# Sharing the coefficient rotation of the third head group between the scalar and vector engines in the prologue

A Trainium2 kernel in raw Bass, reviewed for correctness before it was run.

## The reference

~~~python
import numpy as np
import jax
import jax.numpy as jnp
def _softmax(x, axis=-1):
    return jax.nn.softmax(x, axis=axis)
def _gelu(x):
    return jax.nn.gelu(x, approximate=True)
def _silu(x):
    return jax.nn.silu(x)
def _sigmoid(x):
    return jax.nn.sigmoid(x)
def _layernorm(x, axis=-1, eps=1e-05):
    m = jnp.mean(x, axis=axis, keepdims=True)
    v = jnp.var(x, axis=axis, keepdims=True)
    return (x - m) / jnp.sqrt(v + eps)
def _scatter_add(tgt, idx, src, axis=0):
    return tgt.at[idx].add(src)
def _segment_sum(src, seg, n):
    return jax.ops.segment_sum(src, seg, n)
kernel_name = 'mk_cond_resid_d2_seqx_r4_0ec575'
def setup_inputs(seed: int=0):
    np.random.seed(seed)
    _w = jnp.asarray
    def _rec_inputs():
        import jax
        import jax.numpy as jnp
        _rk = jax.random.key(seed)
        x = -0.0003929 + 0.9999 * jax.random.normal(jax.random.fold_in(_rk, 1), (64, 64, 1024), jnp.float32)
        _lenS = 64 - jax.random.randint(jax.random.fold_in(_rk, 7), (64,), 0, max(1, 64 // 4) + 1, jnp.int32)
        _lenS2 = 64 - jax.random.randint(jax.random.fold_in(_rk, 8), (64,), 0, max(1, 64 // 4) + 1, jnp.int32)
        itok_B_8_3872 = jax.random.randint(jax.random.fold_in(_rk, 11), (64,), 8, 3873, jnp.int32)
        itok_B_0_7 = jax.random.randint(jax.random.fold_in(_rk, 12), (64,), 0, 8, jnp.int32)
        return (x, itok_B_8_3872, itok_B_0_7)
    x, itok_B_8_3872, itok_B_0_7 = _rec_inputs()
    def _L0_cond_setup():
        import math
        import jax, jax.numpy as jnp
        import numpy as np
        H, N, B, L = (64, 64, 16, 1024)
        DT_MIN, DT_MAX = (0.001, 0.1)
        def _get_kernel(log_dt, C, log_A_real, A_imag, length):
            Cc = C[..., 0] + 1j * C[..., 1]
            dt = jnp.exp(log_dt)
            A = -jnp.exp(log_A_real) + 1j * A_imag
            dtA = A * dt[:, None]
            P = dtA[:, :, None] * jnp.arange(length, dtype=jnp.float32)
            Cs = Cc * (jnp.exp(dtA) - 1.0) / A
            K = 2.0 * jnp.einsum('hn,hnl->hl', Cs, jnp.exp(P)).real
            return K
        key = jax.random.key(seed)
        ks = jax.random.split(key, 6)
        u = jax.random.normal(ks[0], (B, H, L), dtype=jnp.float32)
        length = jax.random.randint(ks[1], (B,), 0, L)
        log_dt = jax.random.uniform(ks[2], (H,), dtype=jnp.float32) * (math.log(DT_MAX) - math.log(DT_MIN)) + math.log(DT_MIN)
        C = jax.random.normal(ks[3], (H, N, 2), dtype=jnp.float32)
        log_A_real = jnp.log(0.5 * jnp.ones((H, N), dtype=jnp.float32))
        A_imag = math.pi * jnp.broadcast_to(jnp.arange(N, dtype=jnp.float32), (H, N))
        D = jax.random.normal(ks[4], (H,), dtype=jnp.float32)
        return {'u': u, 'length': length, 'log_dt': log_dt, 'C': C, 'log_A_real': log_A_real, 'A_imag': A_imag, 'D': D}
    _L0_cond_all = _L0_cond_setup()
    _L0_cond_in = {k: v for k, v in _L0_cond_all.items() if k in ('log_dt', 'C', 'log_A_real', 'A_imag', 'D')}
    del _L0_cond_all
    def _L1_cond_setup():
        import jax, jax.numpy as jnp
        import numpy as np
        TOP_K = 2
        LANG_BIAS = 5.0
        SCALING = 32.0 / 16.0
        LANGUAGE_PAD_ID = -1
        key = jax.random.key(seed)
        ks = jax.random.split(key, 6)
        B, T, D, O, E, R = (4, 512, 1024, 1024, 8, 16)
        x = jax.random.normal(ks[0], (B, T, D), dtype=jnp.float32)
        language_ids = jax.random.randint(ks[1], (B,), 0, E).astype(jnp.int64)
        W = jax.random.normal(ks[2], (O, D), dtype=jnp.float32) * (1.0 / np.sqrt(D))
        Wr = jax.random.normal(ks[3], (E, D), dtype=jnp.float32) * (1.0 / np.sqrt(D))
        A = jax.random.normal(ks[4], (E, R, D), dtype=jnp.float32) * (1.0 / np.sqrt(D))
        Bm = jax.random.normal(ks[5], (O, R), dtype=jnp.float32) * 0.0
        Bm = jnp.broadcast_to(Bm, (E, O, R)) + jax.random.normal(ks[5], (E, O, R), dtype=jnp.float32) * 0.02
        return {'x': x, 'language_ids': language_ids, 'W': W, 'Wr': Wr, 'A': A, 'B': Bm}
    _L1_cond_all = _L1_cond_setup()
    _L1_cond_in = {k: v for k, v in _L1_cond_all.items() if k in ('W', 'Wr', 'A', 'B')}
    del _L1_cond_all
    return {'x': x, 'itok_B_8_3872': itok_B_8_3872, 'itok_B_0_7': itok_B_0_7, 'L0_cond_log_dt': _L0_cond_in['log_dt'], 'L0_cond_C': _L0_cond_in['C'], 'L0_cond_log_A_real': _L0_cond_in['log_A_real'], 'L0_cond_A_imag': _L0_cond_in['A_imag'], 'L0_cond_D': _L0_cond_in['D'], 'L1_cond_W': _L1_cond_in['W'], 'L1_cond_Wr': _L1_cond_in['Wr'], 'L1_cond_A': _L1_cond_in['A'], 'L1_cond_B': _L1_cond_in['B']}
def reference(x, itok_B_8_3872, itok_B_0_7, L0_cond_log_dt, L0_cond_C, L0_cond_log_A_real, L0_cond_A_imag, L0_cond_D, L1_cond_W, L1_cond_Wr, L1_cond_A, L1_cond_B):
    import jax
    import jax.numpy as jnp
    def _L0_cond_ref(u, length, log_dt, C, log_A_real, A_imag, D):
        import math
        import jax, jax.numpy as jnp
        import numpy as np
        H, N, B, L = (64, 64, 16, 1024)
        DT_MIN, DT_MAX = (0.001, 0.1)
        def _get_kernel(log_dt, C, log_A_real, A_imag, length):
            Cc = C[..., 0] + 1j * C[..., 1]
            dt = jnp.exp(log_dt)
            A = -jnp.exp(log_A_real) + 1j * A_imag
            dtA = A * dt[:, None]
            P = dtA[:, :, None] * jnp.arange(length, dtype=jnp.float32)
            Cs = Cc * (jnp.exp(dtA) - 1.0) / A
            K = 2.0 * jnp.einsum('hn,hnl->hl', Cs, jnp.exp(P)).real
            return K
        Bq, Hq, Lq = u.shape
        mask = (jnp.arange(Lq) < length[:, None]).astype(u.dtype)
        u_m = u * mask[:, None, :]
        kernel = _get_kernel(log_dt, C, log_A_real, A_imag, Lq)
        n = 2 * Lq
        k_f = jnp.fft.rfft(kernel, n=n)
        u_f = jnp.fft.rfft(u_m, n=n)
        y = jnp.fft.irfft(u_f * k_f, n=n)[..., :Lq]
        y = y + u_m * D[:, None]
        return y * mask[:, None, :]
    def _L1_cond_ref(x, language_ids, W, Wr, A, B):
        import jax, jax.numpy as jnp
        import numpy as np
        TOP_K = 2
        LANG_BIAS = 5.0
        SCALING = 32.0 / 16.0
        LANGUAGE_PAD_ID = -1
        base = jnp.einsum('btd,od->bto', x, W)
        E = Wr.shape[0]
        logits = jnp.einsum('btd,ed->bte', x.astype(jnp.float32), Wr.astype(jnp.float32))
        expert_targets = language_ids
        valid = expert_targets >= 0
        tgt = jnp.where(valid, expert_targets, 0)
        bias = jax.nn.one_hot(tgt, E, dtype=logits.dtype) * LANG_BIAS
        bias = jnp.where(valid[:, None], bias, 0.0)
        logits = logits + bias[:, None, :]
        topw, topi = jax.lax.top_k(logits, TOP_K)
        weights = jax.nn.softmax(topw, axis=-1)
        gates = jnp.sum(jax.nn.one_hot(topi, E, dtype=weights.dtype) * weights[..., None], axis=-2)
        gates = gates.astype(x.dtype)
        h = jnp.einsum('btd,erd->bter', x, A)
        lora_out = jnp.einsum('bter,bte,eor->bto', h, gates, B)
        return base + SCALING * lora_out
    x = x + _L0_cond_ref(x, itok_B_8_3872, L0_cond_log_dt, L0_cond_C, L0_cond_log_A_real, L0_cond_A_imag, L0_cond_D)
    x = x + _L1_cond_ref(x, itok_B_0_7, L1_cond_W, L1_cond_Wr, L1_cond_A, L1_cond_B)
    return x
_drawn_inputs = setup_inputs
def setup_inputs(seed=0):
    import zlib
    import numpy as np
    out = dict(_drawn_inputs(seed))
    spreads = {'L0_cond_log_A_real': (-0.6931471824645996, 0.2)}
    factors = {}
    for name, (base, spread) in spreads.items():
        noise = np.random.default_rng([zlib.crc32(name.encode()), seed]).standard_normal(out[name].shape)
        drawn = base * np.exp(spread * noise) if base else spread * noise
        out[name] = jnp.asarray(drawn.astype(out[name].dtype))
    for name, factor in factors.items():
        out[name] = (out[name] * factor).astype(out[name].dtype)
    return out
~~~

## The kernel before

This version passed the check below.

Parts that the change does not touch are left out, as marked.

~~~python
import math
from contextlib import ExitStack
from functools import partial
import concourse.bass as bass
from concourse import mybir
F32 = mybir.dt.float32
F32R = mybir.dt.float32r
I32 = mybir.dt.int32
U32 = mybir.dt.uint32
ALU = mybir.AluOpType
ACT = mybir.ActivationFunctionType
P = 128
SEQS, HEADS, LEN = 64, 64, 1024
MODES = 64
CH = LEN // P
PAIRS = HEADS // 2
EXPERTS, RANK = 8, 16
ER = EXPERTS * RANK
LANG_BIAS, SCALING = 5.0, 2.0
WCOLS = LEN + ER + EXPERTS
BANKS = [(0, 384), (384, 768), (768, WCOLS)]
BANK_ORDER = (2, 0, 1)
GATE = BANKS[2]
H0 = LEN - GATE[0]
L0 = H0 + ER
SPAN = P
POWERS = SPAN + 1
CARRIED = CH - 1
EVENS, ODDS = slice(0, CARRIED, 2), slice(1, CARRIED - 1, 2)
KPITCH = 2 * P
DUO = 4
DUOS = HEADS // DUO
SQUARE, HALF = 32, LEN // 2
MAGIC = 1.5 * 2.0 ** 23
LN2_HI, LN2_LO = 0.693359375, -2.12194440054690583e-4
TWO_PI = 6.283185
def cond_resid_kernel(nc, x, lengths, languages, log_dt, C, log_A_real, A_imag, D, W, Wr, A, B, out):
    kpad = nc.dram_tensor("kpad", (PAIRS, KPITCH, 2), F32, kind="Internal").ap()
    z_store = nc.dram_tensor("z_store", (2, P, SPAN), F32, kind="Internal").ap()
    kpad_rows = nc.dram_tensor("kpad_rows", (DUO, KPITCH), F32, kind="Internal").ap()
    with ExitStack() as ctx:
        def sb(name, shape, dt=F32):
            return ctx.enter_context(nc.sbuf_tensor(name, shape, dt))
        def pb(name, shape):
            return ctx.enter_context(nc.psum_tensor(name, shape, F32))
        def sem(name):
            return ctx.enter_context(nc.semaphore(name))
# ... lines 48 to 90 left out
        Z = sb("Z", [P, DUO, POWERS])
# ... lines 92 to 102 left out
        DT_RE, TURNS, CC_RE, CC_IM, A_RE, AA_RE, A_IM, AA_IM = range(8)
# ... lines 104 to 158 left out
        W_, A_, WR_, B_ = range(4)
        TILE = [(A_, in_pm, 0), (W_, in_pc, 6), (W_, in_pm, 7), (WR_, in_pm2, 0), (W_, in_pm, 0), (W_, in_pc, 1),
                (W_, in_pm, 2), (W_, in_pc, 3), (W_, in_px, 4), (B_, in_pc, 0), (W_, in_px, 5)]
        WTILES = len(TILE)
# ... lines 163 to 208 left out
        LOOPS = PAIRS // 2 - 2
        START = 16
        FIRST_LOADS = (64, 32 + 16 * 8)
        BLOCK_LOADS = 16 * 8
        FIRST_BLOCKED = 4
        ROUTER = 9
        SCAN = 8
        SWAPS = 3
        DT_STEPS = 16
        A_STEPS = 24
        CC_STEPS = 48
        @block.sync
        def _(sp):
# ... lines 222 to 241 left out
            def block_powers(b, m, first=False):
                n = m - FIRST_BLOCKED
                sp.wait_ge(z2_turned, 2 * b + (n + 2))
                if not first:
                    sp.wait_ge(z_blocks_in, 128 * b + 64 * n)
                sp.dma_start(bass.AP(z_store.tensor, 0, [[SPAN, P], [P * SPAN, 2], [1, SPAN]]),
                             Z2[:, 2 * (m % 2):2 * (m % 2) + 2, :]).then_inc(z_stored, 16)
                if first:
                    sp.wait_ge(b_ready, 8)
# ... lines 251 to 286 left out
            sp.dma_start(kpad[:, P:KPITCH, :], zeros[:, :, :]).then_inc(pad_stored, 16)
            sp.dma_start(kpad_rows[:, P:KPITCH], zeros[0:DUO, 0:P // 2, :].rearrange("h k q -> h (k q)")
                         ).then_inc(pad_stored, 16)
            sp.dma_start(d_col[:, :], D.rearrange("(h a) -> h a", a=1)).then_inc(d_in, 16)
# ... lines 291 to 305 left out
            with nc.allow_non_contiguous_dma(reason="four samples"):
                sp.dma_start(bass.AP(kpad_rows.tensor, P, [[KPITCH, DUO], [1, 1]]), k_first[0:DUO, :]
                             ).then_inc(pad_stored, 16)
            store_row(0)
# ... lines 310 to 355 left out
            store_result(LOOPS + 1, 0)
            def store_last(j, heads):
                n = BANK_ORDER[j]
                c0, c1 = BANKS[n][0], min(BANKS[n][1], LEN)
                sp.wait_ge(pm_free, 3 * PAIRS + j + 1)
                for h in heads:
                    sp.dma_start(bass.AP(out.tensor, (HEADS - 2 + h) * LEN + c0, [[HEADS * LEN, SEQS], [1, c1 - c0]]),
                                 result[1][h * SEQS:(h + 1) * SEQS, c0:c1]).then_inc(result_dma[1], 16)
            store_last(0, range(2))
            store_last(1, range(2))
            store_last(2, range(1))
        def scan_scalar(k, j, h, staged):
            if staged:
                n = 2 * (j % 2) + h
                return scan_tab[:, k - A_RE, n:n + 1]
            return tab[:, k, 2 * j + h:2 * j + h + 1]
        def gen_scalar(k, g, h, staged):
            if staged:
                return gen_tab[:, k, h:h + 1]
            return tab[:, k, DUO * g + h:DUO * g + h + 1]
        @block.gpsimd
        def _(pool):
# ... lines 378 to 380 left out
            vec.affine_select(out=ident[:, :], in_=ident[:, :], compare_op=ALU.not_equal, fill=1.0,
                              base=0, pattern=[[-1, P]], channel_multiplier=1).then_inc(ident_ready, 1)
            vec.iota(pos[:, :], [[-1, POWERS]], base=SPAN, channel_multiplier=0,
                     allow_small_or_imprecise_dtypes=True).then_inc(consts, 1)
            vec.iota(sample_no[:, :], [[P, CH]], base=0, channel_multiplier=1,
# ... lines 386 to 400 left out
            vec.tensor_scalar(bias[:, :], expert_no[:, :], lang_f[:, :], LANG_BIAS, ALU.is_equal, ALU.mult
                              ).then_inc(masks, 1)
            def turn_powers(g, heads):
                pool.wait_ge(z_ready, g + 1)
                for h in heads:
                    ins = vec.tensor_scalar(Z2[:, h, :], Z[:, h, 0:SPAN], gen_scalar(CC_RE, g, h, False), None, ALU.mult)
                ins.then_inc(z_swapped, 1)
            def split_obs(b, m):
                i, s = 2 * b + m, m % 2
                pool.wait_ge(z_ready, b + m // 2 + 1)
                if i > 1:
                    pool.wait_ge(conv_done, i - 1)
                vec.tensor_scalar(zo_hi[s][:, :, :], z_back[s], sigma[:, 0:1], None, ALU.mult).then_inc(zhi_ready, 1)
            def turns_of(g):
                pool.wait_ge(prm_ready, 1)
                pool.wait_ge(angle_ready, g)
                for h in range(DUO):
                    ins = vec.tensor_scalar(turn[:, h, :], pos[:, :], gen_scalar(TURNS, g, h, False), phase[:, 0:1],
                                            ALU.mult, ALU.add)
                ins.then_inc(turn_ready, 1)
            def angles(g):
                pool.wait_ge(turn_ready, g + 1)
                pool.wait_ge(z_ready, g)
                vec.tensor_scalar(angle[:, :, :], turn[:, :, :], MAGIC, None, ALU.add).then_inc(angle_step, 1)
                pool.wait_ge(angle_step, 2 * g)
                vec.tensor_scalar(angle[:, :, :], angle[:, :, :], MAGIC, None, ALU.subtract).then_inc(angle_step, 1)
                pool.wait_ge(angle_step, 2 * g + 1)
                vec.tensor_tensor(angle[:, :, :], angle[:, :, :], turn[:, :, :], ALU.subtract).then_inc(angle_ready, 1)
# ... lines 429 to 438 left out
            for n, (out_half, in_half) in enumerate((halves, halves[::-1])):
                vec.tensor_copy(z_swap[out_half, 2:4, :], Z[in_half, 2:4, 0:SPAN]).then_inc(half_swapped, 1)
                pool.wait_ge(half_swapped, n + 1)
            turn_powers(0, (2, 3))
            turns_of(1)
            pool.wait_ge(b_in, 32)
# ... lines 445 to 449 left out
            turns_of(2)
            pool.wait_ge(ct_full, 2)
            turn_powers(1, range(DUO))
            split_obs(0, 2)
            angles(2)
# ... lines 455 to 457 left out
            def stage_gen(g):
                vec.tensor_copy(gen_tab[:, :, :], tab[:, DT_RE:CC_IM + 1, bass.ds(g * DUO, DUO)]
                                ).then_inc(gen_staged, 1)
            def stage_scan(g):
                vec.tensor_copy(scan_tab[:, :, :], tab[:, A_RE:AA_IM + 1, bass.ds(g * DUO, DUO)]
                                ).then_inc(scan_staged, 1)
            def stage_second(g):
                vec.tensor_copy(second_tab[:, :], tab[:, CC_IM, bass.ds(g * DUO + 2, 2)]).then_inc(second_staged, 1)
            pool.wait_ge(scan, SCAN * 2)
            stage_scan(1)
            stage_second(2)
            split_rows(0, 3)
            with pool.Fori(1, LOOPS) as b:
                pool.wait_ge(z2_turned, 2 * b)
                stage_gen(b + 2)
                pool.wait_ge(scan, SCAN * (2 * b + 2))
                stage_scan(b + 1)
                pool.wait_ge(z2_turned, 2 * b + 1)
                stage_second(b + 2)
            pool.wait_ge(scan, SCAN * (2 * LOOPS + 2))
            stage_scan(LOOPS + 1)
        @block.scalar
        def _(act):
            def weight(k):
                act.wait_ge(wt_full, k + 1)
                turned, hi = tile_views(k, w_hi, bt_hi)
                nc.scalar.activation(hi, turned, ACT.Copy).then_inc(whi_ready, 1)
            def copy_parameters(k, n):
                act.wait_ge(prm_full, n)
                nc.scalar.activation(tab[:, k:k + 2, :], par_psum(k).rearrange("p (k h) -> p k h", k=2), ACT.Copy
                                     ).then_inc(prm_ready, 1)
            def turns_of(g, staged, heads=range(DUO)):
                for h in heads:
                    ins = nc.scalar.activation(turn[:, h, :], pos[:, :], ACT.Identity, bias=phase[:, 0:1],
                                               scale=gen_scalar(TURNS, g, h, staged))
                if heads[-1] == DUO - 1:
                    ins.then_inc(turn_ready, 1)
            def magnitudes(g, staged, reused=False, heads=range(DUO)):
                if reused:
                    act.wait_ge(z_ready, g)
                for h in heads:
                    ins = nc.scalar.activation(mag[:, h, :], pos[:, :], ACT.Exp,
                                               scale=gen_scalar(DT_RE, g, h, staged))
                if heads[-1] == DUO - 1:
                    ins.then_inc(mag_ready, 1)
            def waves(g):
                act.wait_ge(angle_ready, g + 1)
                nc.scalar.activation(angle[:, :, :], angle[:, :, :], ACT.Sin, scale=-TWO_PI).then_inc(sin_ready, 1)
            def swap_powers(g, heads=slice(0, DUO)):
                act.wait_ge(z_ready, g + 1)
                for out_half, in_half in (halves, halves[::-1]):
                    ins = nc.scalar.activation(z_swap[out_half, heads, :], Z[in_half, heads, 0:SPAN], ACT.Copy)
                return ins
            def turn_powers(g, staged):
                if staged:
                    act.wait_ge(z_stored, 32 * g + (START - 16 * FIRST_BLOCKED))
                else:
                    act.wait_ge(ct_full, 2 * g)
                for h in range(DUO):
                    ins = nc.scalar.activation(Z2[:, h, :], Z[:, h, 0:SPAN], ACT.Copy, scale=gen_scalar(CC_RE, g, h, staged))
                ins.then_inc(z_swapped, 1)
            def kernel_row(j):
                act.wait_ge(row_full, j + 1)
                nc.scalar.activation(k_row[j][:, :], row_psum[:, j, :], ACT.Copy).then_inc(k_ready, 1)
            def split_rows(b, m, first=False):
                i, s = 2 * b + m, m % 2
                act.wait_ge(px_full, i + 1)
                if not first:
                    act.wait_ge(ylo_ready, i - 1)
                nc.scalar.activation(xt[s][:, :, :], px[:, :, :], ACT.Copy).then_inc(xt_ready, 1)
                if not first:
                    act.wait_ge(conv_done, i - 1)
                nc.scalar.activation(u_hi[s][:, :, :], px[:, :, :], ACT.Copy).then_inc(uhi_ready, 1)
            def split_turned(b, m):
                i, s = 2 * b + m, m % 2
                act.wait_ge(xt_ready, i + 1)
                act.wait_ge(conv_done, i - 1)
                nc.scalar.activation(u_hi[s][:, :, :], xt[s][:, :, :], ACT.Copy).then_inc(uhi_ready, 1)
            def split_toe(b, m, back=toe_back, first=False):
                i, s = 2 * b + m, m % 2
                act.wait_ge(toe_in[s], 16 * (b + m // 2) + 16)
                if not first:
                    act.wait_ge(near_done, i)
                nc.scalar.activation(t_hi[:, :, :], back[s], ACT.Copy).then_inc(thi_ready, 1)
            def split_obs(b, m, first=False):
                i, s = 2 * b + m, m % 2
                act.wait_ge(z_ready, b + m // 2 + 1)
                if not first:
                    act.wait_ge(conv_done, i - 1)
                nc.scalar.activation(zo_hi[s][:, :, :], z_back[s], ACT.Copy, scale=sigma[:, 0:1]
                                     ).then_inc(zhi_ready, 1)
            def split_ctr(b, m):
                act.wait_ge(ct_full, 2 * b + m + 1)
                nc.scalar.activation(c_hi[:, :, :], ct_psum, ACT.Copy).then_inc(chi_ready, 1)
            def split_ct(b, m):
                act.wait_ge(ct_ready, 2 * b + (m - FIRST_BLOCKED + 1))
                nc.scalar.activation(c_hi[:, :, :], ct[:, :, :], ACT.Copy).then_inc(chi_ready, 1)
            def swap_state(i, chunks, source):
                for out_half, in_half in (halves, halves[::-1]):
                    ins = nc.scalar.activation(swapped[out_half, :, chunks, :], source[in_half, :, chunks, :], ACT.Copy)
                return ins
            def copy_states(b, m, first=False):
                i = 2 * b + m
                act.wait_ge(v_full, i + 1)
# ... lines 562 to 587 left out
            def evacuate(b, m, j):
# ... lines 589 to 594 left out
                nc.scalar.activation(result[s][:, c0:c1], pm[:, n, 0:c1 - c0], ACT.Copy).then_inc(pm_free, 1)
            def store(b, m, c0=0, c1=LEN, heads=range(2)):
                i, s = 2 * b + m, m % 2
                act.wait_ge(pm_free, 3 * i + 6)
                for h in heads:
                    act.dma_start(bass.AP(out.tensor, (2 * i + h) * LEN + c0, [[HEADS * LEN, SEQS], [1, c1 - c0]]),
                                  result[s][h * SEQS:(h + 1) * SEQS, c0:c1]).then_inc(result_dma[s], 16)
            act.sem_inc(pm_free, 3)
            act.sem_inc(z2_turned, 1)
            act.sem_inc(z_stored, START)
            for s in range(2):
# ... lines 606 to 614 left out
            for f in range(2):
                nc.scalar.activation(far_mag[:, f, :], tab[:, DT_RE, :], ACT.Exp, scale=float(SPAN << f)
                                     ).then_inc(far_magged, 1)
            act.wait_ge(par_dve, A_STEPS)
# ... lines 619 to 623 left out
            nc.scalar.activation(xt[0][:, :, :], px[:, :, :], ACT.Copy).then_inc(xt_ready, 1)
            copy_parameters(CC_RE, 2)
            swap_powers(0, slice(0, 2)).then_inc(z_half, 1)
            split_ctr(0, 0)
            kernel_row(0)
# ... lines 629 to 640 left out
            split_states(0, 0, first=True)
            weight(2)
            split_ctr(0, 1)
            kernel_row(1)
            weight(3)
            split_y(0, 0)
            split_rows(0, 1, first=True)
            weight(4)
            weight(5)
            waves(1)
            magnitudes(1, False, reused=True)
            copy_states(0, 1)
            split_toe(0, 1, toe_rows_back)
            weight(6)
            swap_odd(0, 1, 0)
            weight(7)
            swap_odd(0, 1, 1)
            weight(8)
            swap_odd(0, 1, 2)
            weight(9)
            split_states(0, 1)
            weight(10)
            swap_powers(1).then_inc(duo_swapped, 1)
            ratios(0, 0)
            split_gated(0, 0)
            split_rows(0, 2)
            split_y(0, 1)
            split_ctr(0, 2)
            evacuate(0, 0, 0)
            evacuate(0, 0, 1)
            waves(2)
            evacuate(0, 0, 2)
            split_turned(0, 3)
            copy_states(0, 2)
            split_ctr(0, 3)
            swap_odd(0, 2, 0)
            nc.scalar.activation(warm[:, :], phase[:, 0:1], ACT.Exp)
            swap_odd(0, 2, 1)
            split_toe(0, 2)
            swap_odd(0, 2, 2)
            magnitudes(2, False, reused=True, heads=range(3))
            ratios(0, 1)
            split_states(0, 2)
            magnitudes(2, False, heads=range(3, DUO))
            split_gated(0, 1)
            swap_powers(2)
            turn_powers(2, False)
            copy_states(0, 3)
            split_y(0, 2)
            swap_odd(0, 3, 0)
            evacuate(0, 1, 0)
            evacuate(0, 1, 1)
            for n in range(1, 3):
                swap_odd(0, 3, n)
            def step(b, m, rows_left=True, kernels=True):
                split_toe(b, m + 1)
                evacuate(b, m - 1, 2)
                if rows_left:
                    if m == 1:
                        split_obs(b, m + 2)
                    split_ct(b, m + 2)
                split_states(b, m + 1)
                if rows_left and m == 0:
                    split_obs(b, m + 2)
                if kernels and m == 1:
                    nc.scalar.activation(warm[:, :], phase[:, 0:1], ACT.Exp)
                ratios(b, m)
                if kernels and m == 0:
                    act.wait_ge(gen_staged, b)
                    turns_of(None, True)
                    magnitudes(None, True)
                if kernels and m == 1:
                    swap_powers(b + 2)
                    turn_powers(b + 2, True)
                if rows_left:
                    split_turned(b, m + 2)
                split_gated(b, m)
                if kernels and m == 0:
                    nc.scalar.activation(warm[:, :], phase[:, 0:1], ACT.Sin)
                    waves(b + 2)
                if rows_left:
                    copy_states(b, m + 2)
                split_y(b, m + 1)
                for j in range(2):
                    evacuate(b, m, j)
                if rows_left:
                    for n in range(3):
                        swap_odd(b, m + 2, n)
            with act.Fori(1, LOOPS) as b:
                for m in range(2):
                    step(b, m)
            step(LOOPS, 0, kernels=False)
# ... lines 733 to 737 left out
            for j in range(3):
                evacuate(LOOPS + 1, 1, j)
            store(LOOPS + 1, 1, *BANKS[BANK_ORDER[2]], heads=range(1, 2))
            act.wait_ge(result_dma[0], START + 16 * PAIRS)
            act.wait_ge(result_dma[1], START + 16 * PAIRS + 64)
        @block.vector
        def _(dve):
# ... lines 745 to 759 left out
            for h in range(2):
                vec.memset(pick[0:MODES, h, h:h + 1], 1.0)
            vec.tensor_scalar(phase[:, 2:4], phase[:, 0:2], TWO_PI, None, ALU.mult).then_inc(tables, 1)
            def angles(g, more=2):
                dve.wait_ge(turn_ready, g + 1)
                vec.tensor_scalar(angle[:, :, :], turn[:, :, :], MAGIC, None, ALU.add).then_inc(angle_step, 1)
                dve.wait_ge(angle_step, g + 1 + more)
                vec.scalar_tensor_tensor(out=angle[:, :, :], in0=angle[:, :, :], scalar=MAGIC, in1=turn[:, :, :],
# ... lines 768 to 775 left out
            def exact_exp(out, x, n, behind):
                k, q, two_k = ex_k[:, 0:n], ex_q[:, 0:n], ex_2k[:, 0:n]
                yield par_step(vec.tensor_scalar(k, x, 1.0 / math.log(2.0), MAGIC, ALU.mult, ALU.add), behind)
                yield par_step(vec.tensor_scalar(k, k, MAGIC, -126.0, ALU.subtract, ALU.max), behind)
                yield par_step(vec.tensor_scalar(k, k, 127.0, None, ALU.min), behind)
                yield par_step(vec.scalar_tensor_tensor(out=out, in0=k, scalar=-LN2_HI, in1=x,
                                                        op0=ALU.mult, op1=ALU.add), behind)
                yield par_step(vec.scalar_tensor_tensor(out=out, in0=k, scalar=-LN2_LO, in1=out,
                                                        op0=ALU.mult, op1=ALU.add), behind)
                yield par_step(vec.tensor_scalar(q, out, 1.0 / math.factorial(7), None, ALU.mult), behind)
                for m in range(6, 0, -1):
                    yield par_step(vec.scalar_tensor_tensor(out=q, in0=q, scalar=1.0 / math.factorial(m), in1=out,
# ... lines 788 to 794 left out
            dve.wait_ge(par_in, 32)
            par_step(vec.tensor_scalar(dt_im, a_im, step_h[:, :], None, ALU.mult), 1)
            par_step(vec.tensor_scalar(dt_re, a_re, step_h[:, :], -1.0, ALU.mult, ALU.mult), 1)
            par_step(vec.tensor_scalar(revs, dt_im, 1.0 / (2.0 * math.pi), None, ALU.mult), 1)
            par_step(vec.tensor_scalar(par[:, 0, halves[1]], dt_re, 1.0, None, ALU.mult), 1)
            par_step(vec.tensor_scalar(whole, revs, MAGIC, None, ALU.add), 1)
            par_step(vec.tensor_tensor(t1, a_re, a_re, ALU.mult), 1)
            par_step(vec.tensor_scalar(whole, whole, MAGIC, None, ALU.subtract), 1)
            par_step(vec.tensor_tensor(t2, a_im, a_im, ALU.mult), 1)
            par_step(vec.tensor_tensor(par[:, 1, halves[0]], revs, whole, ALU.subtract), 1)
# ... lines 805 to 818 left out
            dve.wait_ge(consts, 3)
            for h in range(DUO):
                ins = vec.tensor_scalar(turn[:, h, :], pos[:, :], gen_scalar(TURNS, 0, h, False), phase[:, 0:1],
                                        ALU.mult, ALU.add)
            ins.then_inc(turn_ready, 1)
# ... lines 824 to 843 left out
            def far_turns():
                for f in range(2):
                    vec.tensor_scalar(far_turn[:, f, :], tab[:, TURNS, :], float(SPAN << f), None, ALU.mult
                                      ).then_inc(far_step, 1)
            def far_phases():
# ... lines 849 to 905 left out
            def kernel_column(m):
                vec.reduce_sum(k_col[m % 2][:, :], ct[:, :, 0:MODES], axis=mybir.AxisListType.X).then_inc(k_ready, 1)
            def rotate_pair(g, j, scalars):
                dve.wait_ge(z_swapped, g + 1)
                for h in (2 * j, 2 * j + 1):
                    ins = vec.scalar_tensor_tensor(out=Z2[:, h, :], in0=z_swap[:, h, :], scalar=scalars[h - 2 * j],
                                                   in1=Z2[:, h, :], op0=ALU.mult, op1=ALU.add)
                ins.then_inc(z2_turned, 1)
            def rotate_powers(g, staged):
                dve.wait_ge(z_swapped, g + 1)
                for h in range(DUO):
                    ins = vec.scalar_tensor_tensor(out=Z2[:, h, :], in0=z_swap[:, h, :],
                                                   scalar=gen_scalar(CC_IM, g, h, staged), in1=Z2[:, h, :],
                                                   op0=ALU.mult, op1=ALU.add)
                ins.then_inc(z2_ready, 1)
            def turn_first_powers():
                dve.wait_ge(prm_ready, 2)
                dve.wait_ge(z_ready, 1)
                for h in range(2):
                    ins = vec.tensor_scalar(Z2[:, h, :], Z[:, h, 0:SPAN], gen_scalar(CC_RE, 0, h, False), None, ALU.mult)
                ins.then_inc(z_half, 1)
            def rotate_first_powers(j):
                if j:
                    dve.wait_ge(z_swapped, 1)
                else:
                    dve.wait_ge(z_half, 2)
                for h in (2 * j, 2 * j + 1):
                    ins = vec.scalar_tensor_tensor(out=Z2[:, h, :], in0=z_swap[:, h, :],
                                                   scalar=gen_scalar(CC_IM, 0, h, False), in1=Z2[:, h, :],
                                                   op0=ALU.mult, op1=ALU.add)
                ins.then_inc((z2_half, z2_ready)[j], 1)
            def scan_states(b, m, staged=True):
                i = 2 * b + m
                start = SCAN * i
                def add(chunks, source, at, name, into=None):
                    for h in range(2):
                        ins = vec.scalar_tensor_tensor(
                            out=state[:, h, chunks, :], in0=source[:, h, at, :],
                            scalar=scan_scalar(name, m if staged else i, h, staged),
                            in1=(state if into is None else into)[:, h, chunks, :], op0=ALU.mult, op1=ALU.add)
                    ins.then_inc(scan, 1)
                dve.wait_ge(evens_ready, i + 1)
# ... lines 948 to 1038 left out
            dve.wait_ge(chunk_ready, 1)
            scanning = scan_states(0, 0, staged=False)
            next(scanning)
            low_weight(1)
# ... lines 1043 to 1050 left out
            dve.wait_ge(xt_ready, 1)
            merge(0, 0)
            low_weight(2)
            split_ctr(0, 1, kernel=False)
            low_weight(3)
            split_y(0, 0)
            low_weight(4)
            low_weight(5)
            scanning = scan_states(0, 1, staged=False)
            next(scanning)
            split_toe(0, 1, toe_rows_back)
            split_obs(0, 1)
            low_weight(6)
            next(scanning)
            low_weight(7)
            next(scanning)
            low_weight(8)
            next(scanning)
            low_weight(9)
            split_states(0, 1)
            low_weight(10)
            powers(1)
            route(0, 0)
            dve.wait_ge(duo_swapped, 1)
            rotate_powers(1, False)
            split_gated(0, 0)
            merge(0, 1)
            split_rows(0, 2)
            split_y(0, 1)
            split_ctr(0, 2)
            split_obs(0, 2)
            turn_rows(0, 3)
            dve.wait_ge(scan_staged, 1)
            scanning = scan_states(0, 2)
            next(scanning)
            split_obs(0, 3)
            split_ctr(0, 3)
            next(scanning)
            next(scanning)
            split_toe(0, 2)
            next(scanning)
            route(0, 1)
            powers(2)
            split_gated(0, 1)
            split_states(0, 2)
            rotate_pair(2, 0, [gen_scalar(CC_IM, 2, h, False) for h in range(2)])
            merge(0, 2)
            scanning = scan_states(0, 3)
            next(scanning)
            split_y(0, 2)
            for _ in scanning:
                pass
            def step(b, m, rows_left=True, kernels=True, ahead=True):
                toe_split = partial(split_toe, b, m + 1)
                if rows_left:
                    obs_split = partial(split_obs, b, m + 2)
                    early, late = (obs_split, toe_split) if m else (toe_split, obs_split)
                    turn_blocks(b, m + 2)
                    early()
                    low_ct(b, m + 2)
                    if kernels and m == 1:
                        powers(b + 2)
                    route(b, m, partial(kernel_column, m + 2), late)
                    turn_rows(b, m + 2)
                else:
                    route(b, m, behind_top=toe_split)
                split_states(b, m + 1)
                if rows_left:
                    split_rows(b, m + 2)
                if kernels and m == 0:
                    angles(b + 2)
                merge(b, m + 1, partial(split_gated, b, m))
                if ahead and m == 0:
                    dve.wait_ge(second_staged, b)
                    rotate_pair(b + 1, 1, [second_tab[:, h:h + 1] for h in range(2)])
                if ahead and m == 1:
                    rotate_pair(b + 2, 0, [gen_scalar(CC_IM, None, h, True) for h in range(2)])
                if rows_left:
                    dve.wait_ge(scan_staged, b + m // 2 + 1)
                    scanning = scan_states(b, m + 2)
                    next(scanning)
                split_y(b, m + 1)
                if rows_left:
                    for _ in scanning:
                        pass
            with dve.Fori(1, LOOPS) as b:
                for m in range(2):
                    step(b, m)
            step(LOOPS, 0, kernels=False)
            step(LOOPS, 1, kernels=False, ahead=False)
            step(LOOPS + 1, 0, rows_left=False, kernels=False, ahead=False)
# ... lines 1142 to 1144 left out
        def _(pe):
            pe.wait_ge(ident_ready, 1)
            def turn_weight(k):
                what, place, n = TILE[k]
                loaded, staged = {W_: (w_in[n], w_rows[n]), A_: (a_in, a_rows), WR_: (wr_in, wr_rows),
                                  B_: (b_ready, b_sorted)}[what]
                pe.wait_ge(loaded, 8 if what == B_ else 16)
# ... lines 1152 to 1154 left out
                if what == WR_:
                    nc.tensor.transpose(place[:, 0:CH * EXPERTS], staged[:, :], ident[0:CH * EXPERTS, 0:CH * EXPERTS]
                                        ).then_inc(wt_full, 1)
                    return
                if what == B_:
                    flat = place.rearrange("p c o -> p (c o)")
                    for f in range(2):
                        for o in range(4):
                            ins = nc.tensor.matmul(
                                flat[:, f * 512 + o:(f + 1) * 512:4],
                                staged[:, f * 4 + o, :, :].rearrange("p e r -> p (e r)"),
                                ident[:, :], is_transpose=True, start=o == 0, stop=True, skip_group_check=True)
                    ins.then_inc(wt_full, 1)
                    return
                for c in range(CH):
                    ins = nc.tensor.matmul(place[:, c, :], staged[:, c * P:(c + 1) * P], ident[:, :], is_transpose=True,
                                           start=c % 4 == 0, stop=True, skip_group_check=True)
                if what == W_:
# ... lines 1173 to 1178 left out
            def kernel_row(j):
                if j:
                    pe.wait_ge(k_ready, j)
                for h in range(2):
                    ins = nc.tensor.matmul(row_psum[:, j, :], pick[:, h, :], Z2[:, 2 * j + h, :], start=h == 0,
                                           stop=h == 1, skip_group_check=True)
                ins.then_inc(row_full, 1)
# ... lines 1186 to 1226 left out
            def control(b, m, alone=False):
# ... lines 1228 to 1239 left out
                ins.then_inc(v_full, 1)
            def turn_powers(b, m, first=False):
                if not first:
                    pe.wait_ge(z2_ready, b + m // 2 + 1)
                for h in range(2):
                    ins = nc.tensor.transpose(ct_psum[:, h, :], Z2[:, 2 * (m % 2) + h, :], ident[:, :])
                ins.then_inc(ct_full, 1)
            def add_lora(n):
                c0, c1 = BANKS[n][0], min(BANKS[n][1], LEN)
# ... lines 1249 to 1252 left out
            def project(b, m, j, c0=0, c1=CH):
# ... lines 1254 to 1263 left out
                if j == 0 and c1 == CH:
                    ins.then_inc(gate_done, 1)
            def turn_gates(b, m, tables_split=None):
                pe.wait_ge(gated_ready, 2 * b + m + 1)
                if tables_split is not None:
                    pe.wait_ge(clo_ready, tables_split)
                nc.tensor.transpose(pg[:, 0:P], gated[:, :, :].rearrange("p e r -> p (e r)"), ident[:, :]
# ... lines 1271 to 1285 left out
            pe.wait_ge(prm_ready, 1)
            turn_parameters(CC_RE)
            keep_busy(pm[:, 2, 0:P], 10)
            pe.wait_ge(z2_half, 1)
            pe.wait_ge(prm_ready, 2)
            turn_powers(0, 0, first=True)
            pe.wait_ge(tables, 2)
            kernel_row(0)
# ... lines 1294 to 1299 left out
            convolve(0, 0, first=True)
            turn_powers(0, 1)
            kernel_row(1)
            pe.wait_ge(k_ready, 2)
# ... lines 1304 to 1331 left out
            pe.wait_ge(gtlo_ready, 1)
            turn_powers(0, 2)
            add_loras(0, 0)
            project(0, 0, 2, 7, 8)
# ... lines 1336 to 1376 left out
_INS = ["x", "itok_B_8_3872", "itok_B_0_7", "L0_cond_log_dt", "L0_cond_C", "L0_cond_log_A_real", "L0_cond_A_imag",
        "L0_cond_D", "L1_cond_W", "L1_cond_Wr", "L1_cond_A", "L1_cond_B"]
def kernel(**inputs):
# ... lines 1380 to 1385 left out
    for name in _INS:
        a = _np.ascontiguousarray(inputs[name])
        arrays[f"in_{name}"] = a
        args.append(nc.dram_tensor(f"in_{name}", a.shape, _mybir.dt.from_np(a.dtype), kind="ExternalInput").ap())
    args.append(nc.dram_tensor("out_0", (SEQS, HEADS, LEN), _mybir.dt.float32, kind="ExternalOutput").ap())
# ... lines 1391 to 1394 left out
~~~

## The change

In the prologue, the scalar engine swapped the halves of all four heads of group 2 and scaled all four by CC_RE before the vector engine could rotate the first pair. The change lets the vector engine scale heads 0 and 1 itself while the scalar engine swaps halves. The scalar engine then scales only heads 2 and 3. The existing `z_half` and `duo_swapped` semaphores carry the new hand-offs, so the first pair reaches `z2_turned` sooner.

~~~diff
--- before.py
+++ after.py
@@ -507,14 +507,14 @@
                 act.wait_ge(z_ready, g + 1)
                 for out_half, in_half in (halves, halves[::-1]):
                     ins = nc.scalar.activation(z_swap[out_half, heads, :], Z[in_half, heads, 0:SPAN], ACT.Copy)
                 return ins
-            def turn_powers(g, staged):
+            def turn_powers(g, staged, heads=range(DUO)):
                 if staged:
                     act.wait_ge(z_stored, 32 * g + (START - 16 * FIRST_BLOCKED))
                 else:
                     act.wait_ge(ct_full, 2 * g)
-                for h in range(DUO):
+                for h in heads:
                     ins = nc.scalar.activation(Z2[:, h, :], Z[:, h, 0:SPAN], ACT.Copy, scale=gen_scalar(CC_RE, g, h, staged))
                 ins.then_inc(z_swapped, 1)
             def kernel_row(j):
                 act.wait_ge(row_full, j + 1)
@@ -682,10 +682,10 @@
             ratios(0, 1)
             split_states(0, 2)
             magnitudes(2, False, heads=range(3, DUO))
             split_gated(0, 1)
-            swap_powers(2)
-            turn_powers(2, False)
+            swap_powers(2).then_inc(duo_swapped, 1)
+            turn_powers(2, False, range(2, DUO))
             copy_states(0, 3)
             split_y(0, 2)
             swap_odd(0, 3, 0)
             evacuate(0, 1, 0)
@@ -1092,9 +1092,19 @@
             route(0, 1)
             powers(2)
             split_gated(0, 1)
             split_states(0, 2)
-            rotate_pair(2, 0, [gen_scalar(CC_IM, 2, h, False) for h in range(2)])
+            dve.wait_ge(ct_full, 4)
+            for h in range(2):
+                ins = vec.tensor_scalar(Z2[:, h, :], Z[:, h, 0:SPAN], gen_scalar(CC_RE, 2, h, False), None, ALU.mult)
+            ins.then_inc(z_half, 1)
+            dve.wait_ge(z_half, 3)
+            dve.wait_ge(duo_swapped, 2)
+            for h in range(2):
+                ins = vec.scalar_tensor_tensor(out=Z2[:, h, :], in0=z_swap[:, h, :],
+                                               scalar=gen_scalar(CC_IM, 2, h, False), in1=Z2[:, h, :],
+                                               op0=ALU.mult, op1=ALU.add)
+            ins.then_inc(z2_turned, 1)
             merge(0, 2)
             scanning = scan_states(0, 3)
             next(scanning)
             split_y(0, 2)
~~~

## The check

The check is the build for the chip, then a run in the instruction-level simulator with its race detector on. The run must end, and the outputs must be finite and agree with the reference within bounds. The ways it can end:

A. it passes
B. a data race: two accesses to the same memory (SBUF, PSUM or DRAM) that nothing orders, a PSUM bank conflict among them
C. a semaphore race: a wait that different increments can meet, or an increment or clear that is not ordered with a wait and can change what the wait sees
D. deadlock or hang: instructions wait on each other for ever, whether the build finds the cycle, the simulator stops, or the run times out
E. NaN or inf turns up in an output or on the way
F. wrong values: finite, but they differ from the reference by more than the check allows
G. a read of memory that was never written or still holds another tile's data, or an access out of bounds
H. the build refuses the kernel: no space, an operand or instruction that the hardware rules do not allow, or a check of the builder such as low-precision accumulation
I. the chip stops the program with an error

## The review, before the run

The risk lies in the new vector-engine block. It reads `Z`, `z_swap`, `tab` and `Z2[:, 0:2]`, and writes `Z2[:, 0:2]`.

**Counts**
- `z_half`: group 0 gives one increment from the scalar engine (`swap_powers(0, slice(0, 2)).then_inc(z_half, 1)`) and one from `turn_first_powers`. The vector engine already waited for 2. The new increment makes 3, and `dve.wait_ge(z_half, 3)` can be met no other way.
- `duo_swapped`: `swap_powers(1)` gives 1 and `swap_powers(2)` gives 2. Only the scalar engine increments it in the code shown.
- `z_swapped`: GpSimd gives 1 and 2. The scalar engine still gives 3, now for heads 2 and 3 only. `rotate_pair(b + 1, 1, ...)` at b=1 waits for 3, which is right for its heads.
- `z2_turned`: 1 from `act.sem_inc`, then 2 here, as before.

**Weaker meaning of `z2_turned` = 2**
- It no longer implies that heads 2 and 3 are scaled.
- SP stores only `Z2[:, 0:2]` at that count.
- GpSimd only fills `gen_tab`, which `turn_powers(2, False, ...)` does not read. Safe.

**Z2 reuse**
- Group 1's readers are the tensor-engine transposes, which give `ct_full` 3 and 4.
- `dve.wait_ge(ct_full, 4)` precedes the overwrite of heads 0 and 1. The scalar engine waits for the same count before heads 2 and 3.
- The two engines write disjoint heads.

**z_swap reuse**
- Group 1's reader is `rotate_powers(1, False)`, whose `z2_ready` leads through the tensor engine to `ct_full`.
- The scalar engine has passed `ct_full` 4 in `split_ctr(0, 3)` before `swap_powers(2)`. Safe.

**tab**
- The vector engine waited for `prm_ready` 2 in `turn_first_powers`. Safe.

**Deadlock**
- `swap_powers(2)` needs `z_ready` 3, which comes from `powers(2)` earlier in the vector stream. `ct_full` 4 depends on group 1 only. No cycle.

**Later overwrite of Z**
- `powers(3)` comes after the waits for `z_half` 3, `duo_swapped` 2 and `z_swapped` 3. Safe.

**Numerics**
- The same fp32 product on another engine. Harmless.

**Read of Z: the least trusted place**
- `powers(2)` on the vector engine writes `Z` and signals `z_ready` 3. Then come `split_gated(0, 1)`, `split_states(0, 2)`, the `ct_full` wait, and `vec.tensor_scalar(Z2[:, h, :], Z[:, h, 0:SPAN], ...)`.
- The old path was ordered. The scalar engine waited for `z_ready` 3 in `swap_powers(2)`, and the vector engine waited for `z_swapped` 3. Now the vector engine reads its own recent output with no `z_ready` wait.
- `ct_full` 4 concerns group 1's `Z2`, so it says nothing about `powers(2)`.
- `duo_swapped` 2 would carry `z_ready` 3, but it is awaited only after the read.
- The helpers in between appear to wait on scalar-engine results. In that stream `split_states(0, 2)` and `split_gated(0, 1)` both stand before `swap_powers(2)`, the first point where the scalar engine observes `z_ready` 3.
- Program order on one engine does not settle it. The Trainium skill's VectorE page says the drain does not make a same-engine read-after-write safe without a semaphore. It reports that one intervening op cleared the hazard on silicon, so hardware might survive, but a race detector works from declared order.
- This code treats same-engine dependencies as needing waits. `turn_first_powers` has `dve.wait_ge(z_ready, 1)` before the same read. `par_step(..., 1)` appears to track dependencies two instructions apart. The new block itself waits on `z_half` between its two stages.
- The missing line is `dve.wait_ge(z_ready, 3)`. Only a wait that covers the write, or an explicit drain, hidden inside `powers`, `split_gated` or `split_states` would close the gap.

The expected report is an unordered write and read of `Z`, heads 0 and 1, both on the vector engine.

A 0.26, B 0.66, C 0.02, D 0.02, E 0.01, F 0.02, G 0.005, H 0.005, I 0.00.

Forecast: B

## The result

The version failed with a data race.

~~~text
RaceCondition: Single-core race (core 0)
READ(Z) without proper synchronization with prior op WRITE(Z) which is DVE instruction #200, but this READ is only synchronized with DVE instructions through #199.
Prior Instruction I-1427 : DVE TensorTensor wait:S[z_swapped]>=2 out=[dt.float32@Z_set:[[516, 128], [1, 516]]] in=[dt.float32@angle_set:[[516, 128], [1, 516]], dt.float32@mag_set:[[516, 128], [1, 516]]] op=AluOpType.mult  update:S[z_ready]++1
Current Instruction I-1433 : DVE TensorScalarPtr wait:S[ct_full]>=4 out=[dt.float32@Z2_set:[[512, 128], [1, 128]]] in=[dt.float32@Z_set:[[516, 128], [1, 128]], dt.float32@tab_set+136:[[512, 128], [1, 1]]] op0=AluOpType.mult reverse0=False op1=AluOpType.bypass reverse1=False apply_transpose=False is_tensor_scalar_addr=False is_scalar_tensor_tensor=False is_tensor_tensor_scan=False negate_second_output=False 
~~~

## The repair

A later version passed the same check. Against the failing version:

~~~diff
--- before.py
+++ after.py
@@ -1087,18 +1087,19 @@
             split_ctr(0, 3)
             next(scanning)
             next(scanning)
             split_toe(0, 2)
             next(scanning)
             route(0, 1)
             powers(2)
             split_gated(0, 1)
             split_states(0, 2)
+            dve.wait_ge(z_ready, 3)
             dve.wait_ge(ct_full, 4)
             for h in range(2):
                 ins = vec.tensor_scalar(Z2[:, h, :], Z[:, h, 0:SPAN], gen_scalar(CC_RE, 2, h, False), None, ALU.mult)
             ins.then_inc(z_half, 1)
             dve.wait_ge(z_half, 3)
             dve.wait_ge(duo_swapped, 2)
             for h in range(2):
                 ins = vec.scalar_tensor_tensor(out=Z2[:, h, :], in0=z_swap[:, h, :],
                                                scalar=gen_scalar(CC_IM, 2, h, False), in1=Z2[:, h, :],
~~~

## Why

**What the tool saw**

The write is I-1427, a vector-engine `TensorTensor` multiply of `angle_set` by `mag_set` into `Z_set`. It covers 516 columns (`DUO` 4 times `POWERS` 129) and carries `S[z_ready]++1`. It is the product that `powers(2)` leaves.

The read is I-1433, the first instruction of the new block:

`ins = vec.tensor_scalar(Z2[:, h, :], Z[:, h, 0:SPAN], gen_scalar(CC_RE, 2, h, False), None, ALU.mult)`

Its scalar operand `tab_set+136` identifies the head. The row pitch of 512 over eight parameters gives 64 per parameter. `CC_RE` is 2, so 2 × 64 + 4 × 2 + h = 136, and h = 0.

The only wait printed on the read is `S[ct_full]>=4`. The tool numbers the write as vector instruction #200 and finds the read ordered only through #199. The read therefore stops one short of the instruction whose output it consumes.

**Why nothing orders the two**

`ct_full` is raised by the tensor engine's transposes of `Z2`. The fourth count belongs to group 1, so it protects the reuse of `Z2[:, 0:2]` and says nothing of group 2's `Z`.

Two later waits do not help. `dve.wait_ge(duo_swapped, 2)` would carry the write, because the scalar engine's `swap_powers(2)` first does `act.wait_ge(z_ready, g + 1)`, which is 3. But it stands after the read. `dve.wait_ge(z_half, 3)` also comes after, and waits on the reading instructions themselves.

Program order on the vector engine did not order this pair for the detector.

Before the change the vector engine did not read `Z` here. The scalar engine read it behind `z_ready` 3, and `rotate_pair(2, 0, ...)` waited for `z_swapped` 3 before touching `Z2`. The change moved the read of `Z` for heads 0 and 1 to the vector engine and left the `z_ready` wait behind in the scalar stream.

**The repair**

The only added line is `dve.wait_ge(z_ready, 3)` ahead of the `ct_full` wait. Groups 0, 1 and 2 raise `z_ready` to 1, 2 and 3. Group 3's powers come only in the loop, later in the same vector stream. So 3 is reached exactly when I-1427 completes.

That one instruction writes all four heads, so the wait covers h = 1 as well. It adds no cycle: the increment stands earlier in the vector stream than the wait, and its own wait, `z_swapped` 2, is met by GpSimd's work on group 1.

This is a cure: the reader now waits for completion of the write. All other lines in the repair's diff are context. The `ct_full`, `z_half` and `duo_swapped` waits, the `z_swapped` counts and the scalar engine's narrowed range are unchanged, and the repaired version passed with them.

**What is not settled**

Which earlier wait carried the order as far as #199 is not shown. The bodies of `split_gated` and `split_states` are left out, so the instructions between the two are unknown. The run stopped at this report, so no output values are known for the failing version.

## On a chip

The stale read might not show: the Trainium skill's VectorE page reports stale same-engine reads on trn2 when no semaphore separates two consecutive vector instructions, and says one intervening vector instruction removed the effect. `split_gated(0, 1)` and `split_states(0, 2)` stand between the write and the read and probably contain such instructions, but their bodies are left out and nothing shown runs this sequence on a chip, so the order rests on luck of spacing rather than on a wait.

## The review in hindsight

The forecast and the cause were both right. The deciding step was to ask what each wait proves: "`ct_full` 4 concerns group 1's `Z2`, so it says nothing about `powers(2)`", followed by the remark that `duo_swapped` 2 "is awaited only after the read".

The comparison with `turn_first_powers`, which has `dve.wait_ge(z_ready, 1)` before the same read, supplied the missing line. The repair is exactly that line, `dve.wait_ge(z_ready, 3)`.

The review also did not let program order on one engine close the question. The chance left to A rested on a possible wait inside the helpers between write and read. The report settles that: the read is ordered through #199 and the write is #200.

The other items, such as the counts of `z_half`, `duo_swapped` and `z_swapped`, agree with the repaired version passing with them unchanged. No real flaw shows.

## What to carry to other kernels

When work moves from one engine to another, list every operand that the new engine now reads or writes and find the wait that orders each one; the wait that the old engine held does not move with the instruction. On the vector engine, a producer on the same engine needs a wait that covers its write, or an explicit drain, too, because program order alone did not satisfy the race detector here, and the Trainium skill's VectorE page reports stale same-engine reads on silicon. A wait that protects the reuse of the output buffer need not prove anything about the input, and a wait that would cover the input must stand before the read.
